# A change to a kernel

A Trainium2 kernel in Tile for eight cores. Each change is traced through the code before it is run; then its result is given, and at the end why.

## The inputs

From the reference program:

~~~python
kernel_name = 'mk_metaformer_d1_conv_nchw384_0df0a3'
~~~

The reference program's inputs, by name, type and shape, before any split over the cores:

~~~text
x: bfloat16 [8, 384, 32, 32]
L0_conv_qkv_w: bfloat16 [384, 1152]
L0_conv_qkv_b: bfloat16 [1152]
L0_conv_proj_w: bfloat16 [384, 384]
L0_conv_proj_b: bfloat16 [384]
L0_conv_mlp_w1: bfloat16 [2, 192]
L0_conv_mlp_b1: bfloat16 [192]
L0_conv_mlp_w2: bfloat16 [192, 8]
L0_conv_mlp_b2: bfloat16 [8]
L0_ffn_W1: bfloat16 [1536, 384]
L0_ffn_b1: bfloat16 [1536]
L0_ffn_W2: bfloat16 [384, 1536]
L0_ffn_b2: bfloat16 [384]
~~~

## The kernel

This version passes the check below. Parts that the changes do not touch are left out, as marked.

~~~python
from contextlib import ExitStack
import ml_dtypes
import numpy as np
import concourse.bass as bass
from concourse import mybir
from concourse.libnrt import PhysicalAddress, get_dma_mask_from_physical, logical_to_physical_core_id
F = mybir.dt.float32
B = mybir.dt.bfloat16
ACT = mybir.ActivationFunctionType
ALU = mybir.AluOpType
AX = mybir.AxisListType
ET = mybir.EngineType
LIM = 127.99999
SHIFT = 60.0
SC = 48.0 ** -0.5
def input_shard_spec():
    return {"x": (("core_a", "core_b", "hbm"), None, None, None)}
def fl(ap):
    return ap.rearrange("p a b -> p (a b)")
def _consts():
    u, cc = np.meshgrid(31.0 - np.arange(63), 31.0 - np.arange(64), indexing="ij")
    rel = np.stack([u.reshape(-1), cc.reshape(-1), np.full(4032, 31.0)]).astype(ml_dtypes.bfloat16)
    return rel
def _group_masks():
    p, m = np.arange(128)[:, None], np.arange(12)[None]
    row = m * 128 + p
    m1 = -np.stack([(row // 307 == g) / (307.0 * 384.0) for g in range(5)], 1)
    m2 = -np.stack([(row[:, :3] // 76 == g) / (76.0 * 1536.0) for g in range(5)], 1)
    return np.concatenate([m1.reshape(128, 60), m2.reshape(128, 15)], 1).astype(np.float32)
def kernel(tc, ins, outs):
# ... lines 31 to 35 left out
    W1, b1, W2, b2 = ins["L0_ffn_W1"], ins["L0_ffn_b1"], ins["L0_ffn_W2"], ins["L0_ffn_b2"]
    egrid = nc.dram_tensor("egrid", [8, 4032], B)
    bgrid = nc.dram_tensor("bgrid", [8, 4032], F)
# ... lines 39 to 43 left out
    with tc.sbuf_pool(name="c", bufs=1) as c, tc.sbuf_pool(name="w", bufs=2) as w, \
# ... lines 45 to 50 left out
        ones = c.tile([128, 128], B, name="ones")
        nc.vector.memset(ones[:], 1.0)
        warm = c.tile([128, 512], B, name="warm")
        nc.vector.memset(warm[:], 1.0)
        rel = ep.tile([128, 4032], B, name="rel")
        w1s = c.tile([128, 192], B, name="w1s")
        for g in range(2):
            nc.sync.dma_start(out=w1s[32 * g:32 * g + 2], in_=mw1[:, :])
            nc.sync.dma_start(out=w1s[32 * g + 2:32 * g + 3], in_=mb1[:].unsqueeze(0))
            nc.gpsimd.dma_start(out=rel[32 * g:32 * g + 3], in_=reld[:, :])
        xt = c.tile([128, 3, 1024], B, name="xt")
        xv = x[0].rearrange("(k p) h w -> p k (h w)", p=128)
# ... lines 63 to 65 left out
        idb = c.tile([128, 128], B, name="idb")
        nc.sync.dma_start(out=idb[:], in_=idbd[:, :])
        w2b = c.tile([128, 3, 8], B, name="w2b")
        nc.vector.memset(w2b[:], 0.0)
        wraw = c.tile([128, 3, 1152], B, name="wraw")
        nc.sync.dma_start(out=wraw[:], in_=qkv_w[:, :].rearrange("(k p) n -> p k n", p=128))
        nc.sync.dma_start(out=w2b[:, 0], in_=mw2[0:128, :])
        nc.sync.dma_start(out=w2b[0:64, 1], in_=mw2[128:192, :])
        nc.sync.dma_start(out=w2b[64:128, 2], in_=mw2[128:192, :])
        bqb = c.tile([128, 8], B, name="bqb")
        nc.vector.memset(bqb[:], 0.0)
        for hh in range(2):
            nc.sync.dma_start(
                out=bqb[hh * 64:hh * 64 + 48, 0:4],
                in_=qkv_b[0:384].rearrange("(j e d) -> e d j", e=2, d=48)[hh])
        idf = c.tile([128, 128], F, name="idf")
        nc.sync.dma_start(out=idf[:], in_=idd[:, :])
        w1t = c.tile([128, 3, 1536], B, name="w1t")
        nc.sync.dma_start_transpose(out=w1t[:], in_=W1[:, :])
        w2t = c.tile([128, 12, 384], B, name="w2t")
        nc.sync.dma_start_transpose(out=w2t[:], in_=W2[:, :])
        for hh in range(2):
            nc.sync.dma_start(
                out=bqb[hh * 64:hh * 64 + 48, 4:8],
                in_=qkv_b[768:1152].rearrange("(j e d) -> e d j", e=2, d=48)[hh])
        small = c.tile([128, 18], B, name="small")
        nc.sync.dma_start(out=small[:, 0:3], in_=proj_b[:].rearrange("(k p) -> p k", p=128))
        nc.sync.dma_start(out=small[:, 3:6], in_=b2[:].rearrange("(k p) -> p k", p=128))
        nc.sync.dma_start(out=small[:, 6:18], in_=b1[:].rearrange("(k p) -> p k", p=128))
        gmk = c.tile([128, 75], F, name="gmk")
        nc.sync.dma_start(out=gmk[:], in_=gmd[:, :])
        b2r = c.tile([1, 384], B, name="b2r")
        nc.sync.dma_start(out=b2r[:], in_=b2[:].unsqueeze(0))
        b1r = c.tile([1, 128], B, name="b1r")
        nc.sync.dma_start(out=b1r[:], in_=b1[1408:1536].unsqueeze(0))
        onesf = c.tile([128, 128], F, name="onesf")
        nc.vector.memset(onesf[:], 1.0)
        mhalf = c.tile([128, 4], F, name="mhalf")
        nc.vector.memset(mhalf[:], -0.5)
        w2f = c.tile([128, 3, 32], F, name="w2f")
        nc.vector.memset(w2f[:], 0.0)
        qT = [c.tile([128, 1024], B, name=f"qT{j}") for j in range(4)]
        kT = [c.tile([128, 1024], B, name=f"kT{j}") for j in range(4)]
        vs = [c.tile([128, 8, 2, 64], B, name=f"vs{j}") for j in range(4)]
        wqk = [c.tile([128, 3, 2, 2, 64], B, name=f"wqk{j}") for j in range(4)]
# ... lines 111 to 113 left out
        wp = c.tile([128, 4, 384], B, name="wp")
        nc.gpsimd.memset(wp[:], 0.0)
        xn = c.tile([128, 3, 1024], B, name="xn", tag="xn")
        hidA = ep.tile([128, 4, 1008], F, name="hidA")
        hidB = ep.tile([128, 2, 1008], F, name="hidB")
        def warmup(ap, n):
            for _ in range(n):
                nc.tensor.matmul(ap, lhsT=ones[:], rhs=warm[:], start=True, stop=True)
        def relmm(i, pre):
            ps = psS.tile([128, 2, 512], F, name="ps", tag="s")
            warmup(ps[:, 0], pre)
            for e in range(1 if i < 4 else 2):
                for m in range(2):
                    g = slice(32 * m, 32 * m + 3)
                    if i < 4:
                        o = i * 1008 + m * 504
                        nc.tensor.matmul(ps[:, m, 0:504], lhsT=w1s[g, 0:128], rhs=rel[g, o:o + 504],
                                         start=True, stop=True)
                    else:
                        o = (2 * e + i - 4) * 1008 + m * 504
                        nc.tensor.matmul(ps[64 * e:64 * e + 64, m, 0:504], lhsT=w1s[g, 128:192],
                                         rhs=rel[g, o:o + 504], start=True, stop=True, skip_group_check=True)
            dst = hidA[:, i] if i < 4 else hidB[:, i - 4]
            nc.scalar.activation(dst.rearrange("p (m f) -> p m f", m=2), ps[:, :, 0:504], ACT.Gelu, scale=1.0 / 31.0)
        gp = []
        def gridmm(kc):
            for m in range(2):
                for q in range(4):
                    hid = hidA[:, q] if kc == 0 else hidB[:, q % 2]
                    nc.tensor.matmul(gp[m][32 * q:32 * q + 32, 0:504], lhsT=w2f[:, 0 if kc == 0 else 1 + q // 2],
                                     rhs=hid[:, m * 504:m * 504 + 504],
                                     start=(kc == 0), stop=(kc == 1), skip_group_check=True)
        def ln_sq(src, n):
            sq = w.tile([128, 3, 512], B, name="sq", tag="sq")
            sl = slice(n * 512, (n + 1) * 512)
            nc.vector.tensor_tensor(sq[:], src[:, :, sl], src[:, :, sl], op=ALU.mult)
            return sq
        def ln_sum(src, n, sq, pool, tag):
            ps = pool.tile([128, 512], F, name="lns", tag=tag)
            for i in range(4):
                for k in range(3):
                    o = n * 512 + i * 128
                    nc.tensor.matmul(ps[:, i:i + 1], lhsT=src[:, k, o:o + 128], rhs=ones[:, 0:1],
                                     start=(k == 0), stop=(k == 2), skip_group_check=True)
            for i in range(4):
                for k in range(3):
                    nc.tensor.matmul(ps[:, 4 + i:5 + i], lhsT=sq[:, k, i * 128:(i + 1) * 128], rhs=ones[:, 0:1],
                                     start=(k == 0), stop=(k == 2), skip_group_check=True)
            return ps
        def ln_small(ps, eps):
            s8 = w.tile([128, 8], F, name="s8", tag="s8")
            nc.vector.tensor_scalar(s8[:], ps[:, 0:8], 1.0 / 384.0, None, op0=ALU.mult)
            hl = w.tile([128, 12], B, name="hl", tag="hl")
            m2 = w.tile([128, 4], F, name="m2", tag="m2")
            nc.vector.tensor_tensor(m2[:], s8[:, 0:4], s8[:, 0:4], op=ALU.mult)
            var = w.tile([128, 4], F, name="var", tag="var")
# ... lines 170 to 175 left out
        def bcol(ap):
            return ap.broadcast_to([128, 128])
        def ln_bm(hl, mb):
            for i in range(4):
                o = mb[:, i * 128:(i + 1) * 128]
                nc.tensor.matmul(o, lhsT=bcol(hl[:, i:i + 1]), rhs=idb[:], start=True, stop=False, skip_group_check=True)
                nc.tensor.matmul(o, lhsT=bcol(hl[:, 4 + i:5 + i]), rhs=idb[:], start=False, stop=True, skip_group_check=True)
        def ln_br(hl, rb):
            for i in range(4):
                nc.tensor.matmul(rb[:, i * 128:(i + 1) * 128], lhsT=bcol(hl[:, 8 + i:9 + i]), rhs=idb[:],
                                 start=True, stop=True, skip_group_check=True)
        def ln_d(src, n, mb):
            d = w.tile([128, 3, 512], B, name="d", tag="d")
            nc.vector.tensor_tensor(d[:], src[:, :, n * 512:(n + 1) * 512], mb.unsqueeze(1).broadcast_to([128, 3, 512]),
                                    op=ALU.subtract)
            return d
        def ln_r(rb, act):
            rs = w.tile([128, 512], B, name="rs", tag="rs")
            if act:
                nc.scalar.activation(rs[:], rb, ACT.Copy)
            else:
                nc.vector.tensor_copy(rs[:], rb)
            return rs
        def ln_m(dst, n, d, rs):
            nc.vector.tensor_tensor(dst[:, :, n * 512:(n + 1) * 512], d[:], rs[:].unsqueeze(1).broadcast_to([128, 3, 512]),
                                    op=ALU.mult)
        def wpad(j):
            for t in range(2):
                nc.gpsimd.tensor_copy(wqk[j][:, :, t, :, 0:48],
                                      wraw[:, :, t * 384 + j * 96:t * 384 + j * 96 + 96].rearrange("p k (e d) -> p k e d", e=2))
        def rev(n):
            hi = 1023 - n * 512
            lo = hi - 512
            return slice(hi, lo if lo >= 0 else None, -1)
        def qk_mm(j, t, n, ps):
            for k in range(3):
                nc.tensor.matmul(ps, lhsT=fl(wqk[j][:, k, t]), rhs=xn[:, k, n * 512:(n + 1) * 512],
                                 start=(k == 0), stop=(k == 2))
        wps = psM.tile([128, 512], F, name="wps", tag="mi")
        warmup(wps[:], 8)
        bqf = c.tile([128, 4], F, name="bqf")
# ... lines 217 to 228 left out
        mb0 = psS.tile([128, 2, 512], F, name="mb0", tag="s")
        warmup(mb0[:, 0], 2)
        ln_bm(hl0, mb0[:, 0])
        br0 = psM.tile([128, 512], F, name="br0", tag="mi")
# ... lines 233 to 239 left out
        gp.append(psV.tile([128, 512], F, name="gp0", tag="pv"))
        gp.append(psM.tile([128, 512], F, name="gp1", tag="mi"))
        gridmm(0)
        mb1 = psS.tile([128, 2, 512], F, name="mb1", tag="s")
        ln_bm(hl1, mb1[:, 0])
        br1 = psS.tile([128, 512], F, name="br1", tag="s")
# ... lines 246 to 250 left out
        kq0 = psS.tile([128, 2, 512], F, name="kq0", tag="s")
        warmup(kq0[:, 0], 1)
        qk_mm(0, 1, 0, kq0[:, 0])
        gm = c.tile([128, 2], F, name="gm")
# ... lines 255 to 258 left out
        tp = psS.tile([128, 2, 512], F, name="tp", tag="s")
        nc.tensor.transpose(tp[0:1, 0, 0:128], gm[:, 0:1], idf[:])
        kq0q = psS.tile([128, 512], F, name="kq0q", tag="s")
# ... lines 262 to 266 left out
        smf = c.tile([128, 18], F, name="smf")
# ... lines 268 to 276 left out
        E = [ea.tile([128, 2, 63, 32], B, name=f"E{j}") for j in range(4)]
        gr = c.tile([1, 32], F, name="gr")
        gz = c.tile([128, 1], F, name="gz")
        gr4 = c.tile([1, 4, 32], F, name="gr4")
        nbias = c.tile([128, 1], F, name="nbias")
        eg = c.tile([128, 2, 504], B, name="eg")
        def gmax():
            nc.vector.tensor_reduce(gr[:], tp[0:1, 0, 0:128].rearrange("p (q h) -> p h q", q=4), AX.X, ALU.max)
            nc.vector.tensor_copy(gr4[:], gr[:].unsqueeze(1).broadcast_to([1, 4, 32]))
            nc.tensor.matmul(tp[:, 1, 0:1], lhsT=fl(gr4[:]), rhs=onesf[0:1, 0:1], start=True, stop=True)
            nc.vector.tensor_scalar(nbias[:], tp[:, 1, 0:1], -1.0, SHIFT, op0=ALU.mult, op1=ALU.add)
            nc.vector.tensor_copy(gz[:], gp[1][:, 503:504])
            qk(0)
            qk(1)
        def egrid_exp():
            for m in range(2):
                nc.scalar.activation(eg[:, m], gp[m][:, 0:504], ACT.Exp, bias=nbias[:, 0:1])
            for q in range(4):
                (nc.sync if q % 2 else nc.gpsimd).dma_start(out=egrid[:, q * 1008:(q + 1) * 1008],
                                                            in_=fl(eg[32 * q:32 * q + 8]))
            for lo, hi in ((16, 32), (32, 60), (0, 16)):
                for e in range(2):
                    for a in range(4):
                        (nc.gpsimd if lo == 16 and e else nc.sync).dma_start(
                            out=E[0][32 * a:32 * a + 32, e, lo:hi],
                            in_=bass.AP(tensor=egrid, offset=e * 4032 + (a + lo) * 64,
                                        ap=[[1, 32], [64, hi - lo], [1, 32]]))
            for j in range(1, 4):
                for a in range(4):
                    nc.sync.dma_start(
                        out=E[j][32 * a:32 * a + 32].rearrange("p e r w -> p (e r) w")[:, 0:123],
                        in_=bass.AP(tensor=egrid, offset=2 * j * 4032 + a * 64, ap=[[1, 32], [64, 123], [1, 32]]))
        def kq1():
            ps = psS.tile([128, 2, 512], F, name="kq1", tag="s")
            qk_mm(0, 1, 1, ps[:, 0])
            qk_mm(0, 0, 1, ps[:, 1])
            nc.vector.tensor_copy(kT[0][:, 512:1024], ps[:, 0])
            nc.vector.tensor_scalar(qT[0][:, rev(1)], ps[:, 1], bqf[:, 0:1], None, op0=ALU.add)
        def mi_tile(pv):
            if pv:
                return psV.tile([128, 512], F, name="mip", tag="pv")
            return psM.tile([128, 512], F, name="mim", tag="mi")
        def q_proj(j, n, pv=False):
            ps = mi_tile(pv)
            qk_mm(j, 0, n, ps[:])
            if pv:
                return lambda: nc.scalar.activation(qT[j][:, rev(n)], ps[:], ACT.Identity, bias=bqf[:, j:j + 1])
            return lambda: nc.vector.tensor_scalar(qT[j][:, rev(n)], ps[:], bqf[:, j:j + 1], None, op0=ALU.add)
        def k_proj(j, n, pv=False):
            ps = mi_tile(pv)
            qk_mm(j, 1, n, ps[:])
            if pv:
                return lambda: nc.scalar.activation(kT[j][:, n * 512:(n + 1) * 512], ps[:], ACT.Copy)
            return lambda: nc.vector.tensor_copy(kT[j][:, n * 512:(n + 1) * 512], ps[:])
        vtile = []
        def v_proj(j, n, pv=False):
            ps = mi_tile(pv)
            for i in range(4):
                kt = 4 * n + i
                for k in range(3):
                    nc.tensor.matmul(ps[:, i * 96:(i + 1) * 96], lhsT=xn[:, k, kt * 128:(kt + 1) * 128],
                                     rhs=wraw[:, k, 768 + j * 96:864 + j * 96], start=(k == 0), stop=(k == 2),
                                     skip_group_check=True)
            vtile[:] = [ps]
            return lambda: nc.vector.tensor_copy(vs[j][:, 4 * n:4 * n + 4, :, 0:48],
                                                 ps[:, 0:384].rearrange("p (t e d) -> p t e d", t=4, e=2))
        oT = [c.tile([128, 1024], B, name=f"oT{j}") for j in range(4)]
        def norm_a(j, n, pv):
            ou = w.tile([128, 512], B, name="ou", tag=f"ou{(2 * j + n) % 2}")
            nc.vector.tensor_copy(ou[:], pv[:])
            return ou
        def norm_b(ou, mi=False, share=None, off=384):
            lp = mi_tile(not mi)[:, 0:8] if share is None else share[:, off:off + 8]
            for q in range(4):
                nc.tensor.matmul(lp[:, 2 * q:2 * q + 2], lhsT=ou[:, q * 128:(q + 1) * 128], rhs=sel[:],
                                 start=True, stop=True, skip_group_check=True)
            return lp
        def norm_c(lp):
            lr = w.tile([128, 8], F, name="lr", tag="lr")
            nc.vector.reciprocal(lr[:], lp)
            lb = w.tile([128, 8], B, name="lb", tag="lb")
            nc.vector.tensor_copy(lb[:], lr[:])
            return lb
        def norm_d(lb, mi=False, to=None):
            rb = mi_tile(not mi) if to is None else to
            for q in range(4):
                for hh in range(2):
                    nc.tensor.matmul(rb[64 * hh:64 * hh + 64, q * 128:(q + 1) * 128],
                                     lhsT=lb[:, 2 * q + hh:2 * q + hh + 1].broadcast_to([128, 64]), rhs=idb[:],
                                     start=True, stop=True, skip_group_check=True)
            return rb
        def norm_e(j, n, rb, ou):
            nc.vector.tensor_tensor(oT[j][:, rev(1 - n)], rb[:], ou[:], op=ALU.mult)
        nq = c.tile([128, 4, 2], F, name="nq")
        nqf = c.tile([128, 2], F, name="nqf")
        chk = c.tile([1, 8], F, name="chk")
        flag = c.tile([1, 1], mybir.dt.int32, name="flag")
        def norms_sq(j, i):
            sq = w.tile([128, 1024], B, name=f"nsq{i}", tag=f"nsq{i}")
            src = (qT, kT)[i][j]
            nc.vector.tensor_tensor(sq[:], src[:], src[:], op=ALU.mult)
            nsq[j, i] = sq
        def norms_mm(j, pv=False):
            ps = mi_tile(pv)
            for i, sq in enumerate([nsq.pop((a, b)) for a in (j, j + 1) for b in range(2)]):
                for b in range(8):
                    o = 16 * i + 2 * b
                    nc.tensor.matmul(ps[:, o:o + 2], lhsT=sq[:, b * 128:(b + 1) * 128], rhs=hsel[:],
                                     start=True, stop=True, skip_group_check=True)
            return lambda: nc.vector.tensor_reduce(
                nq[:, j:j + 2].rearrange("p j i -> p (j i)"), ps[:, 0:64].rearrange("p (i f) -> p i f", i=4), AX.X, ALU.max)
        nsq = {}
        def check_a(pv=False):
# ... lines 390 to 394 left out
            def ev():
                nc.vector.tensor_reduce(chk[:, 0:2], ps[0:1, 0:256].rearrange("p (i f) -> p i f", i=2), AX.X, ALU.max)
                dd = c.tile([1, 8], F, name="dd")
# ... lines 398 to 407 left out
            return ev
        def check_load():
            flagv.append(nc.values_load(flag[:], engines=(ET.PE, ET.Activation, ET.DVE, ET.Pool, ET.SP), min_val=0, max_val=1))
        flagv = []
        nm1 = c.tile([128, 5], F, name="nm1")
        nm2 = c.tile([128, 5], F, name="nm2")
        gms = c.tile([128, 75], F, name="gms")
        def bin_sums(pv=False):
            ps = mi_tile(pv)
            for m in range(12):
# ... lines 418 to 420 left out
            for m in range(3):
                for k in range(12):
                    nc.tensor.matmul(ps[:, 12 + m:13 + m], lhsT=w2t[:, k, m * 128:(m + 1) * 128], rhs=ones[:, 0:1],
                                     start=(k == 0), stop=(k == 11), skip_group_check=True)
            def ev():
                for o, n in ((0, 12), (12, 3)):
                    v = slice(5 * o, 5 * (o + n))
                    nc.vector.tensor_tensor(gms[:, v].rearrange("p (g m) -> p g m", g=5),
                                            gmk[:, v].rearrange("p (g m) -> p g m", g=5),
                                            ps[:, o:o + n].unsqueeze(1).broadcast_to([128, 5, n]), op=ALU.mult)
            return ev
        def bin_means(pv=False):
            ps = mi_tile(pv)
            nc.tensor.matmul(ps[:, 0:75], lhsT=onesf[:], rhs=gms[:], start=True, stop=True)
            def ev():
                nc.vector.tensor_reduce(nm1[:], ps[:, 0:60].rearrange("p (g m) -> p g m", g=5), AX.X, ALU.add)
                nc.vector.tensor_reduce(nm2[:], ps[:, 60:75].rearrange("p (g m) -> p g m", g=5), AX.X, ALU.add)
            return ev
        def bin_apply(wt, g, gs, nm):
            v = wt[:, :, g * gs:(g + 1) * gs]
            nc.scalar.activation(v, v, ACT.Sign, bias=nm[:, g:g + 1])
        def vbias(pv=False):
            ps = mi_tile(pv)
            for m in range(3):
                for j in range(4):
                    nc.tensor.matmul(ps[:, m:m + 1], lhsT=wp[:, j, m * 128:(m + 1) * 128], rhs=bqb[:, 4 + j:5 + j],
                                     start=(j == 0), stop=(j == 3), skip_group_check=True)
            def ev():
                nc.vector.tensor_copy(smf[:], small[:])
                nc.vector.tensor_tensor(pbf, pbf, ps[:, 0:3], op=ALU.add)
            return ev
        t = c.tile([128, 3, 1024], B, name="t")
        tn = c.tile([128, 3, 1024], B, name="tn", tag="xn")
        def proj(n, m):
            ps = psS.tile([128, 512], F, name="psp", tag="s")
            sl = slice(n * 512, (n + 1) * 512)
            nc.tensor.matmul(ps[:], lhsT=idb[:], rhs=xt[:, m, sl], start=True, stop=False)
            for j in range(4):
                nc.tensor.matmul(ps[:], lhsT=wp[:, j, m * 128:(m + 1) * 128], rhs=oT[j][:, sl],
                                 start=False, stop=(j == 3))
            nc.scalar.activation(t[:, m, sl], ps[:], ACT.Identity, bias=pbf[:, m:m + 1])
        def proj_sq(n, m):
            sl = slice(n * 512, (n + 1) * 512)
            if n not in sq2:
                sq2[n] = w.tile([128, 3, 512], B, name="sq", tag="sq")
            nc.vector.tensor_tensor(sq2[n][:, m], t[:, m, sl], t[:, m, sl], op=ALU.mult)
        l2, sq2 = {}, {}
        def ln2_a(n):
            st_ = ln_sum(t, n, sq2[n], psM, "mi")
            l2[n] = ln_small(st_, 1e-5)
        def ln2_b(n):
            mb = psS.tile([128, 2, 512], F, name="mb2", tag="s")
            ln_bm(l2[n], mb[:, 0])
            br = psV.tile([128, 512], F, name="br2", tag="pv")
            ln_br(l2[n], br[:])
            d = ln_d(t, n, mb[:, 0])
            rs = ln_r(br[:], True)
            ln_m(tn, n, d, rs)
        def exact_attention():
            Ef = [E[j][:].rearrange("p e r w -> p (e r w)").bitcast(F) for j in range(4)]
            relx = E[0][:].rearrange("p e r w -> p (e r w)")
            hA = Ef[1][:, 0:1008]
            bgs = Ef[1][:, 1008:2016].rearrange("p (m f) -> p m f", m=2)
            sb = Ef[0][:, 0:1024]
            pe_ = Ef[1][:, 0:1024]
            st_ = w.tile([128, 8], F, name="lr", tag="lr")
            gx = [psV.tile([128, 512], F, name="gx0", tag="pv"), psM.tile([128, 512], F, name="gx1", tag="mi")]
            nc.sync.dma_start(out=relx[0:3], in_=reld[:, :])
            for q in range(4):
                for half in range(2):
                    ch = 128 if half == 0 else 64
                    ps = psS.tile([128, 2, 512], F, name="psx", tag="s")
                    for m in range(2):
                        o = q * 1008 + m * 504
                        nc.tensor.matmul(ps[0:ch, m, 0:504], lhsT=w1s[0:3, half * 128:half * 128 + ch],
                                         rhs=relx[0:3, o:o + 504], start=True, stop=True)
                    nc.scalar.activation(hA[0:ch].rearrange("p (m f) -> p m f", m=2), ps[0:ch, :, 0:504], ACT.Gelu,
                                         scale=1.0 / 31.0)
                    for m in range(2):
                        nc.tensor.matmul(gx[m][32 * q:32 * q + 32, 0:504], lhsT=w2f[0:ch, half],
                                         rhs=hA[0:ch, m * 504:m * 504 + 504], start=(half == 0), stop=(half == 1),
                                         skip_group_check=True)
            for m in range(2):
                nc.vector.tensor_copy(bgs[:, m], gx[m][:, 0:504])
            for q in range(4):
                nc.sync.dma_start(out=bgrid[:, q * 1008:(q + 1) * 1008], in_=fl(bgs[32 * q:32 * q + 8]))
            nc.scalar.preload_act_table_set("natural_log_exp_and_others")
            for h in range(8):
                j, hh = h // 2, h % 2
                r = slice(64 * hh, 64 * hh + 64)
                bw = Ef[2 + h % 2][:, 0:1920].rearrange("p (r w) -> p r w", w=32)
                for a in range(4):
                    nc.sync.dma_start(out=bw[32 * a:32 * a + 32],
                                      in_=bass.AP(tensor=bgrid, offset=h * 4032 + a * 64, ap=[[1, 32], [64, 60], [1, 32]]))
                for qb in range(8):
                    ps = psS.tile([128, 2, 512], F, name="psx", tag="s")
                    for m in range(2):
                        nc.tensor.matmul(ps[:, m], lhsT=qT[j][r, qb * 128:(qb + 1) * 128],
                                         rhs=kT[j][r, m * 512:(m + 1) * 512], start=True, stop=True)
                    nc.vector.scalar_tensor_tensor(sb, in0=fl(ps[:]), scalar=SC, in1=fl(bw[:, 4 * qb:4 * qb + 32]),
                                                   op0=ALU.mult, op1=ALU.add)
                    nc.vector.tensor_reduce(st_[:, 0:1], sb, AX.X, ALU.max)
                    nc.vector.tensor_scalar(st_[:, 1:2], st_[:, 0:1], -1.0, None, op0=ALU.mult)
                    nc.scalar.activation(pe_, sb, ACT.Exp, bias=st_[:, 1:2])
                    nc.vector.tensor_reduce(st_[:, 2:3], pe_, AX.X, ALU.add)
                    nc.vector.reciprocal(st_[:, 3:4], st_[:, 2:3])
                    nc.vector.tensor_scalar(pe_, pe_, st_[:, 3:4], None, op0=ALU.mult)
                    pt_ = psS.tile([128, 2, 512], F, name="ptx", tag="s")
                    for kt in range(8):
                        nc.tensor.transpose(fl(pt_[:])[:, kt * 128:(kt + 1) * 128], pe_[:, kt * 128:(kt + 1) * 128], idf[:])
                    pb = ptp.tile([128, 2, 512], B, name="p")
                    nc.scalar.activation(fl(pb[:]), fl(pt_[:]), ACT.Copy)
                    po = psV.tile([128, 512], F, name="pox", tag="pv")
                    for kt in range(8):
                        nc.tensor.matmul(po[r, 0:128], lhsT=vs[j][:, kt, hh], rhs=fl(pb[:])[:, kt * 128:(kt + 1) * 128], start=(kt == 0), stop=(kt == 7))
                    hi = 1023 - 128 * qb
                    nc.vector.tensor_copy(oT[j][r, hi:(hi - 128 if hi >= 128 else None):-1], po[r, 0:128])
        units = [(j, n, kt) for j in range(4) for n in range(2) for kt in range(8)]
        N = len(units)
        C = N // 2
        fill, dve = {}, {}
        def at(step, f, *a):
            fill.setdefault(step, []).append((f, a))
        def dv(step, f, *a):
            dve.setdefault(step, []).append((f, a))
        at(0, bin_sums)
        at(1, bin_means)
# ... lines 548 to 555 left out
        at(5, vbias, True)
        queue = []
        for j in (2, 3):
            for dl, f, n in ((-1, q_proj, 0), (-1, k_proj, 0), (1 if j == 2 else 0, k_proj, 1), (2 if j == 2 else 0, q_proj, 1), (3, v_proj, 0), (5, v_proj, 1)):
                queue.append((8 * j + dl, 8 * j - 10, f, (j, n)))
        for j, cs in enumerate(((15, 14), (17, 16), (20, 19), (25, 24))):
            for i in range(2):
                dv(cs[i], norms_sq, j, i)
        queue.append((22, 18, norms_mm, (0,)))
        queue.append((26, 26, norms_mm, (2,)))
        queue.append((27, 27, check_a, ()))
        stile, ptile, pvt = {}, {}, {}
        def qk(i):
            j, n, kt = units[i]
            s = psS.tile([128, 2, 512], F, name="s", tag="s")
            qo = 512 * (1 - n)
            for hh in range(2):
                r = slice(64 * hh, 64 * hh + 64)
                nc.tensor.matmul(s[:, hh], lhsT=kT[j][r, kt * 128:(kt + 1) * 128], rhs=qT[j][r, qo:qo + 512],
                                 start=True, stop=True)
            stile[i] = s
        def soft(i):
            p = ptp.tile([128, 2, 512], B, name="p")
            nc.scalar.activation(p[:], stile.pop(i)[:], ACT.Exp, scale=SC)
            ptile[i] = p
        def mult(i):
            j, n, kt = units[i]
            p = ptile[i]
            ro = 4 * kt + 16 * (1 - n)
            ew = E[j][:, :, ro:ro + 16].rearrange("p e a b -> p e (a b)")
            (nc.gpsimd if i % 8 in ((0, 2, 5) if i >= 16 else (0, 4)) and i < N - 5 else nc.vector).tensor_tensor(p[:], p[:], ew, op=ALU.mult)
        def pvm(i):
            j, n, kt = units[i]
            if kt == 0 and (j, n) not in pvt:
                pvt[j, n] = psV.tile([128, 512], F, name="pv", tag="pv")
            pv = pvt[j, n]
            p = ptile.pop(i)
            for hh in range(2):
                nc.tensor.matmul(pv[64 * hh:64 * hh + 64, :], lhsT=vs[j][:, kt, hh], rhs=p[:, hh],
                                 start=(kt == 0), stop=(kt == 7), skip_group_check=True)
# ... lines 596 to 598 left out
        hsel = c.tile([128, 2], B, name="hsel")
# ... lines 600 to 602 left out
        sel = c.tile([128, 2], B, name="sel")
        nc.vector.tensor_copy(sel[:, 0:1], idf[:, 48:49])
        nc.vector.tensor_copy(sel[:, 1:2], idf[:, 112:113])
        MS = 3
        evs, normq, half = [], [], None
        nmul = npv = 0
        mulcy = {}
        cy = 0
        def norm1(j, n, ou, share=None):
            lp = norm_b(ou, True, share)
            return lambda: normq.append((cy + 1, norm2, (j, n, ou, norm_c(lp))))
        def norm2(j, n, ou, lb):
            rb = norm_d(lb, True)
            return lambda: norm_e(j, n, rb, ou)
        def pv_batch():
            nonlocal npv, half
            if npv < N - 8 and npv + 3 in mulcy and mulcy[npv + 3] < cy - 1 + (2 if cy >= C else 0):
                for i in range(npv, npv + 4):
                    pvm(i)
                npv += 4
                j, n, kt = units[npv - 1]
                if kt == 7 and (j, n) != (3, 0):
                    half = (j, n)
        while cy < C or npv < N - 8 or half or queue:
            if cy < C:
                if cy == 0:
                    egrid_exp()
                soft(2 * cy)
                soft(2 * cy + 1)
                if cy == 0:
                    kq1()
                if cy + 1 < C:
                    qk(2 * cy + 2)
                    qk(2 * cy + 3)
            crossed = half is not None
            if half:
                normq.append((cy + 1, norm1, half + (norm_a(*half, pvt.pop(half)),)))
                half = None
            for f in evs:
                f()
            evs = []
            for f, a in dve.pop(cy, []):
                f(*a)
            todo = list(range(nmul, min(N, 2 * cy, nmul + (3 if cy < 12 else 4)))) if cy >= MS else []
            for i in todo:
                mult(i)
                mulcy[i] = cy
            nmul += len(todo)
            if not crossed:
                pv_batch()
            for f, a in fill.pop(cy, []):
                evs.append(f(*a))
            if not evs:
                ready = sorted((q for q in queue if q[1] <= cy), key=lambda q: q[0])
                if normq and normq[0][0] <= cy < C - 1 and not (ready and ready[0][0] <= cy + 1):
                    _, f, a = normq.pop(0)
                    evs.append(f(*a))
                elif ready:
                    queue.remove(ready[0])
                    evs.append(ready[0][2](*ready[0][3]))
                    if normq and normq[0][0] <= cy and ready[0][2] is v_proj and normq[0][1] is norm1:
                        evs.insert(0, norm1(*normq.pop(0)[2], share=vtile[0]))
            if crossed:
                pv_batch()
            cy += 1
        for f in evs:
            f()
        left = [(a[0], a[1], a[2], a[3] if f is norm2 else None) for _, f, a in normq]
        check_load()
        ou0 = norm_a(3, 0, pvt.pop((3, 0)))
        for i in range(nmul, N):
            mult(i)
        for g in range(5):
            bin_apply(w1t, g, 307, nm1)
        sq2[0] = w.tile([128, 3, 512], B, name="sq", tag="sq")
        sq2[1] = w.tile([128, 3, 512], B, name="sq", tag="sq")
        def upto_ln2():
            proj(1, 0)
            ln2_a(0)
            proj(1, 1)
            ln2_b(0)
            proj(1, 2)
            for m in range(3):
                proj_sq(1, m)
        with tc.If(flagv[0] > 0) as cmp_:
            exact_attention()
            for m in range(3):
                proj(0, m)
                proj_sq(0, m)
            upto_ln2()
        with cmp_.Else():
            pvt[3, 1] = psM.tile([128, 512], F, name="pv31", tag="mi")
            for i in range(npv, npv + 4):
                pvm(i)
            left.append((3, 0, ou0, None))
            assert len(left) <= 3
            lps = psV.tile([128, 512], F, name="lps", tag="pv")
            lpa = [None if lb_ is not None else norm_b(o_, share=lps, off=8 * k) for k, (_, _, o_, lb_) in enumerate(left)]
            lba = [left[k][3] if lp_ is None else norm_c(lp_) for k, lp_ in enumerate(lpa)]
            for i in range(npv + 4, N - 2):
                pvm(i)
            for k, (j_, n_, o_, _) in enumerate(left):
                rbs = psS.tile([128, 512], F, name=f"rbs{k}", tag="s")
                norm_e(j_, n_, norm_d(lba[k], to=rbs), o_)
            for i in range(N - 2, N):
                pvm(i)
            ou = norm_a(3, 1, pvt.pop((3, 1)))
            proj(0, 0)
            lb = norm_c(norm_b(ou))
            proj(0, 1)
            proj_sq(0, 0)
            rb = norm_d(lb)
            norm_e(3, 1, rb, ou)
            proj(0, 2)
            proj_sq(0, 1)
            proj_sq(0, 2)
            upto_ln2()
        att.close()
        lt = st.enter_context(tc.sbuf_pool(name="late", bufs=1, reuse_waits="tile"))
        def gscale(mx, tp, tag):
            mx1 = c.tile([128, 1], F, name="mx1" + tag)
            nc.vector.tensor_reduce(mx1[:], mx[:], AX.X, ALU.max)
            nc.tensor.matmul(tp, lhsT=mx1[:, 0:1].broadcast_to([128, 128]), rhs=idf[:], start=True, stop=True)
            g = c.tile([128, 4], F, name="g" + tag)
            nc.vector.tensor_reduce(g[:, 0:1], tp, AX.X, ALU.max)
            nc.vector.tensor_scalar(g[:, 1:2], g[:, 0:1], 1e-5, 1.0 / 128.0, op0=ALU.add, op1=ALU.mult)
            nc.vector.reciprocal(g[:, 2:3], g[:, 1:2])
            return g[:, 2:3]
        y = lt.tile([128, 12, 1024], B, name="y")
        mx = c.tile([128, 24], F, name="mx")
        def ffn1(n, m, i):
            pool, tag = ((psS, "s"), (psS, "s"), (psS, "s"), (psV, "pv"))[i % 4 if i >= 4 else i % 3]
            sl = slice(n * 512, (n + 1) * 512)
            ps = pool.tile([128, 512], F, name="psf", tag=tag)
            last = i == 23
            if last:
                nc.scalar.preload_act_table_set("gelu_and_others")
                nc.tensor.matmul(ps[:], lhsT=b1r[0:1, :], rhs=warm[0:1, :], start=True, stop=False)
            for k in range(3):
                nc.tensor.matmul(ps[:], lhsT=w1t[:, k, m * 128:(m + 1) * 128], rhs=tn[:, k, sl],
                                 start=(k == 0 and not last), stop=(k == 2))
            if not last:
                nc.scalar.activation(y[:, m, sl], ps[:], ACT.Identity, bias=b1f[:, m:m + 1])
            nc.vector.tensor_reduce(mx[:, 12 * n + m:12 * n + m + 1], ps[:] if last else y[:, m, sl], AX.X, ALU.max, apply_absolute_value=True)
            if last:
                nc.scalar.activation(y[:, m, sl], ps[:], ACT.Copy)
        for m in range(4):
            ffn1(0, m, m)
            if m == 1:
                ln2_a(1)
            bin_apply(w2t, m, 76, nm2)
        ln2_b(1)
        ev57 = lt.tile([128, 3, 3072], B, name="ev57")
        def sends(cc, items):
            for arm in tc.SwitchCoreId([ET.Pool], n=512):
                r = arm.logical % 8
                def phys(q):
                    return logical_to_physical_core_id(arm.logical - r + q, arm.node_id_4, trn_type="TRN2")
                dst = phys(0)
                pa = PhysicalAddress.from_phys(dst)
                total = {}
                if all(q != r for q, *_ in items):
                    cc.wait_entry_barrier(synchronizes=[items[0][1]])
                for q, d_ap, s_ap, k in items:
                    mask = get_dma_mask_from_physical(phys(q), dst)
                    total.setdefault(k, [0, []])
                    total[k][0] += bin(mask).count("1")
                    total[k][1].append(d_ap)
                    if q == r:
                        cc.remote_dma(d_ap, s_ap, remote_sem=cc.sems[k], pid=pa.pnc, routing_id=pa.rid,
                                      dma_engine_mask=mask)
                if r == 0:
                    for k, (n, aps) in total.items():
                        cc.wait_inc(cc.sems[k], n, acquire=aps)
        ev = [lt.tile([128, 5, 512], B, name=f"ev{i}") for i in range(6)]
        cc = st.enter_context(tc.collective(replica_groups=[list(range(8))],
                                            shared_outs=[ev57[:]] + [e[:] for e in ev], sems=7))
        sends(cc, [(5 + r, ev57[:, r], fl(t[:]), 6) for r in range(3)])
        for k in tc.Switch({ET.SP: pid}, 8):
            if k == 0:
                for r in range(3):
                    nc.sync.dma_start(out=outs[0][5 + r].rearrange("(k p) h w -> p k (h w)", p=128),
                                      in_=ev57[:, r].rearrange("p (k f) -> p k f", k=3))
        for i in range(4, 24):
            ffn1(i // 12, i % 12, i)
            if i == 8:
                bin_apply(w2t, 4, 76, nm2)
        gt = psS.tile([128, 2, 512], F, name="gt", tag="s")
        accs = [psS.tile([128, 2, 512], F, name=f"acc{o}", tag="s") for o in range(2)]
        acc = [accs[0][:, 0], accs[0][:, 1], accs[1][:, 0], accs[1][:, 1],
               psV.tile([128, 512], F, name="acc2", tag="pv")[:], psM.tile([128, 512], F, name="acc3", tag="mi")[:]]
        warmup(acc[5], 4)
        s1 = gscale(mx, gt[:, 0, 0:128], "1")
        warmup(gt[:, 1], 8)
        for i in range(6):
            nc.tensor.matmul(acc[i], lhsT=b2r[0:1, (i // 2) * 128:(i // 2 + 1) * 128], rhs=warm[0:1, :], start=True, stop=False)
        def ffn2(m, o, n):
            nc.tensor.matmul(acc[2 * o + n], lhsT=w2t[:, m, o * 128:(o + 1) * 128], rhs=y[:, m, n * 512:(n + 1) * 512],
                             start=False, stop=(m == 11))
        for m in range(12):
            for sl in ((slice(0, 512), slice(512, 1024)) if m == 0 else (slice(0, 1024),)):
                nc.scalar.activation(y[:, m, sl], y[:, m, sl], ACT.Gelu, scale=s1)
                nc.vector.tensor_scalar(y[:, m, sl], y[:, m, sl], LIM, None, op0=ALU.min)
            if m < 6:
                for n in range(2):
                    for o in range(3):
                        ffn2(m, o, n)
        pieces = [(o, n) for o in range(3) for n in range(2)]
        z = [lt.tile([128, 512], F, name=f"z{i}") for i in range(6)]
        ob = [tn[:, o, n * 512:(n + 1) * 512] for o, n in pieces]
        mz = c.tile([128, 6], F, name="mz")
        def zev(i):
            nc.vector.tensor_reduce(mz[:, i:i + 1], acc[i], AX.X, ALU.max, apply_absolute_value=True)
            nc.scalar.activation(z[i][:], acc[i], ACT.Copy)
        for i, (o, n) in enumerate(pieces):
            for m in range(6, 12):
                ffn2(m, o, n)
            if i in (1, 3):
                zev(i - 1)
            if i in (1, 3, 4, 5):
                zev(i)
        s2 = gscale(mz, gt[:, 0, 128:256], "2")
        for i, (o, n) in enumerate(pieces):
            nc.vector.tensor_scalar(z[i][:], z[i][:], s2, LIM, op0=ALU.mult, op1=ALU.min)
            nc.vector.scalar_tensor_tensor(ob[i], in0=z[i][:], scalar=-LIM, in1=t[:, o, n * 512:(n + 1) * 512],
                                           op0=ALU.max, op1=ALU.add)
        for grp in ((0, 1), (2, 3), (4, 5)):
            sends(cc, [(r, ev[i][:, r], ob[i], i) for i in grp for r in range(5)])
        for k in tc.Switch({ET.SP: pid}, 8):
            if k == 0:
                for i, (o, n) in enumerate(pieces):
                    nc.sync.dma_start(
                        out=outs[0][0:5, o * 128:(o + 1) * 128].rearrange(
                            "r p h w -> p r (h w)")[:, :, n * 512:(n + 1) * 512],
                        in_=ev[i][:])
~~~

## The check

Each version is built for the chip and then run in the instruction-level simulator with its race detector on. The run must end, and the outputs must be finite and agree with the reference within bounds. A version can fail by a data race, a semaphore race, a deadlock, NaN or inf, wrong values, a read of memory that it has not written, or a refusal by the build. The simulator fills memory that was never written with NaN and refuses most reads of bytes that still belong to an earlier tile. Tile gives a tile its slot at its first write; tiles of one tag take their slots in the order in which the code first writes them, while other ready work may be reordered; a deadlock over slots is found when the kernel is built.

## Change 1, to the kernel above

~~~diff
--- before.py
+++ after.py
@@ -94,10 +94,12 @@
         nc.sync.dma_start(out=small[:, 6:18], in_=b1[:].rearrange("(k p) -> p k", p=128))
         gmk = c.tile([128, 75], F, name="gmk")
         nc.sync.dma_start(out=gmk[:], in_=gmd[:, :])
-        b2r = c.tile([1, 384], B, name="b2r")
-        nc.sync.dma_start(out=b2r[:], in_=b2[:].unsqueeze(0))
-        b1r = c.tile([1, 128], B, name="b1r")
-        nc.sync.dma_start(out=b1r[:], in_=b1[1408:1536].unsqueeze(0))
+        b2r = c.tile([128, 384], B, name="b2r")
+        nc.sync.dma_start(out=b2r[:], in_=b2[:].unsqueeze(0).broadcast_to([128, 384]))
+        b1r = c.tile([128, 128], B, name="b1r")
+        nc.sync.dma_start(out=b1r[:], in_=b1[1408:1536].unsqueeze(0).broadcast_to([128, 128]))
+        nc.gpsimd.tensor_scalar(b2r[:], b2r[:], 1.0 / 128.0, None, op0=ALU.mult)
+        nc.gpsimd.tensor_scalar(b1r[:], b1r[:], 1.0 / 128.0, None, op0=ALU.mult)
         onesf = c.tile([128, 128], F, name="onesf")
         nc.vector.memset(onesf[:], 1.0)
         mhalf = c.tile([128, 4], F, name="mhalf")
@@ -471,7 +473,7 @@
         def ln2_b(n):
             mb = psS.tile([128, 2, 512], F, name="mb2", tag="s")
             ln_bm(l2[n], mb[:, 0])
-            br = psV.tile([128, 512], F, name="br2", tag="pv")
+            br = psM.tile([128, 512], F, name="br2", tag="mi")
             ln_br(l2[n], br[:])
             d = ln_d(t, n, mb[:, 0])
             rs = ln_r(br[:], True)
@@ -484,7 +486,8 @@
             sb = Ef[0][:, 0:1024]
             pe_ = Ef[1][:, 0:1024]
             st_ = w.tile([128, 8], F, name="lr", tag="lr")
-            gx = [psV.tile([128, 512], F, name="gx0", tag="pv"), psM.tile([128, 512], F, name="gx1", tag="mi")]
+            gxt = psS.tile([128, 2, 512], F, name="gx", tag="s")
+            gx = [gxt[:, 0], gxt[:, 1]]
             nc.sync.dma_start(out=relx[0:3], in_=reld[:, :])
             for q in range(4):
                 for half in range(2):
@@ -530,7 +533,7 @@
                         nc.tensor.transpose(fl(pt_[:])[:, kt * 128:(kt + 1) * 128], pe_[:, kt * 128:(kt + 1) * 128], idf[:])
                     pb = ptp.tile([128, 2, 512], B, name="p")
                     nc.scalar.activation(fl(pb[:]), fl(pt_[:]), ACT.Copy)
-                    po = psV.tile([128, 512], F, name="pox", tag="pv")
+                    po = psM.tile([128, 512], F, name="pox", tag="mi")
                     for kt in range(8):
                         nc.tensor.matmul(po[r, 0:128], lhsT=vs[j][:, kt, hh], rhs=fl(pb[:])[:, kt * 128:(kt + 1) * 128], start=(kt == 0), stop=(kt == 7))
                     hi = 1023 - 128 * qb
@@ -623,7 +626,7 @@
                 j, n, kt = units[npv - 1]
                 if kt == 7 and (j, n) != (3, 0):
                     half = (j, n)
-        while cy < C or npv < N - 8 or half or queue:
+        while cy < C:
             if cy < C:
                 if cy == 0:
                     egrid_exp()
@@ -665,22 +668,23 @@
             if crossed:
                 pv_batch()
             cy += 1
+        for i in range(nmul, N):
+            mult(i)
         for f in evs:
             f()
+        if half:
+            normq.append((cy, norm1, half + (norm_a(*half, pvt.pop(half)),)))
+        check_load()
         left = [(a[0], a[1], a[2], a[3] if f is norm2 else None) for _, f, a in normq]
-        check_load()
-        ou0 = norm_a(3, 0, pvt.pop((3, 0)))
-        for i in range(nmul, N):
-            mult(i)
+        assert len(left) <= 2 and N - 16 <= npv <= N - 8
         for g in range(5):
             bin_apply(w1t, g, 307, nm1)
-        sq2[0] = w.tile([128, 3, 512], B, name="sq", tag="sq")
-        sq2[1] = w.tile([128, 3, 512], B, name="sq", tag="sq")
-        def upto_ln2():
+        for n in range(2):
+            sq2[n] = w.tile([128, 3, 512], B, name="sq", tag="sq")
+        def rest():
             proj(1, 0)
-            ln2_a(0)
+            ln2_b(0)
             proj(1, 1)
-            ln2_b(0)
             proj(1, 2)
             for m in range(3):
                 proj_sq(1, m)
@@ -689,34 +693,37 @@
             for m in range(3):
                 proj(0, m)
                 proj_sq(0, m)
-            upto_ln2()
+            ln2_a(0)
+            rest()
         with cmp_.Else():
+            for i in range(npv, N - 8):
+                pvm(i)
+            ou0 = norm_a(3, 0, pvt.pop((3, 0)))
             pvt[3, 1] = psM.tile([128, 512], F, name="pv31", tag="mi")
-            for i in range(npv, npv + 4):
-                pvm(i)
+            pvm(N - 8)
+            pvm(N - 7)
             left.append((3, 0, ou0, None))
-            assert len(left) <= 3
-            lps = psV.tile([128, 512], F, name="lps", tag="pv")
+            lps = psS.tile([128, 512], F, name="lps", tag="s")
             lpa = [None if lb_ is not None else norm_b(o_, share=lps, off=8 * k) for k, (_, _, o_, lb_) in enumerate(left)]
             lba = [left[k][3] if lp_ is None else norm_c(lp_) for k, lp_ in enumerate(lpa)]
-            for i in range(npv + 4, N - 2):
-                pvm(i)
+            pvm(N - 6)
+            pvm(N - 5)
             for k, (j_, n_, o_, _) in enumerate(left):
                 rbs = psS.tile([128, 512], F, name=f"rbs{k}", tag="s")
                 norm_e(j_, n_, norm_d(lba[k], to=rbs), o_)
-            for i in range(N - 2, N):
-                pvm(i)
-            ou = norm_a(3, 1, pvt.pop((3, 1)))
-            proj(0, 0)
-            lb = norm_c(norm_b(ou))
-            proj(0, 1)
-            proj_sq(0, 0)
-            rb = norm_d(lb)
+            pvm(N - 4)
+            pvm(N - 3)
+            for m in range(3):
+                proj(0, m)
+                if m == 0:
+                    pvm(N - 2)
+                    pvm(N - 1)
+                    ou = norm_a(3, 1, pvt.pop((3, 1)))
+                proj_sq(0, m)
+            ln2_a(0)
+            rb = norm_d(norm_c(norm_b(ou, True)), True)
             norm_e(3, 1, rb, ou)
-            proj(0, 2)
-            proj_sq(0, 1)
-            proj_sq(0, 2)
-            upto_ln2()
+            rest()
         att.close()
         lt = st.enter_context(tc.sbuf_pool(name="late", bufs=1, reuse_waits="tile"))
         def gscale(mx, tp, tag):
@@ -737,7 +744,7 @@
             last = i == 23
             if last:
                 nc.scalar.preload_act_table_set("gelu_and_others")
-                nc.tensor.matmul(ps[:], lhsT=b1r[0:1, :], rhs=warm[0:1, :], start=True, stop=False)
+                nc.tensor.matmul(ps[:], lhsT=b1r[:], rhs=warm[:], start=True, stop=False)
             for k in range(3):
                 nc.tensor.matmul(ps[:], lhsT=w1t[:, k, m * 128:(m + 1) * 128], rhs=tn[:, k, sl],
                                  start=(k == 0 and not last), stop=(k == 2))
@@ -774,7 +781,7 @@
                 if r == 0:
                     for k, (n, aps) in total.items():
                         cc.wait_inc(cc.sems[k], n, acquire=aps)
-        ev = [lt.tile([128, 5, 512], B, name=f"ev{i}") for i in range(6)]
+        ev = [lt.tile([128, 4, 512], B, name=f"ev{i}") for i in range(6)]
         cc = st.enter_context(tc.collective(replica_groups=[list(range(8))],
                                             shared_outs=[ev57[:]] + [e[:] for e in ev], sems=7))
         sends(cc, [(5 + r, ev57[:, r], fl(t[:]), 6) for r in range(3)])
@@ -791,11 +798,13 @@
         accs = [psS.tile([128, 2, 512], F, name=f"acc{o}", tag="s") for o in range(2)]
         acc = [accs[0][:, 0], accs[0][:, 1], accs[1][:, 0], accs[1][:, 1],
                psV.tile([128, 512], F, name="acc2", tag="pv")[:], psM.tile([128, 512], F, name="acc3", tag="mi")[:]]
-        warmup(acc[5], 4)
+        def bias2(i):
+            nc.tensor.matmul(acc[i], lhsT=b2r[:, (i // 2) * 128:(i // 2 + 1) * 128], rhs=warm[:], start=True, stop=False)
+        bias2(5)
         s1 = gscale(mx, gt[:, 0, 0:128], "1")
-        warmup(gt[:, 1], 8)
-        for i in range(6):
-            nc.tensor.matmul(acc[i], lhsT=b2r[0:1, (i // 2) * 128:(i // 2 + 1) * 128], rhs=warm[0:1, :], start=True, stop=False)
+        for i in range(5):
+            bias2(i)
+        warmup(gt[:, 1], 2)
         def ffn2(m, o, n):
             nc.tensor.matmul(acc[2 * o + n], lhsT=w2t[:, m, o * 128:(o + 1) * 128], rhs=y[:, m, n * 512:(n + 1) * 512],
                              start=False, stop=(m == 11))
@@ -827,11 +836,11 @@
             nc.vector.scalar_tensor_tensor(ob[i], in0=z[i][:], scalar=-LIM, in1=t[:, o, n * 512:(n + 1) * 512],
                                            op0=ALU.max, op1=ALU.add)
         for grp in ((0, 1), (2, 3), (4, 5)):
-            sends(cc, [(r, ev[i][:, r], ob[i], i) for i in grp for r in range(5)])
+            sends(cc, [(r, ev[i][:, r - 1], ob[i], i) for i in grp for r in range(1, 5)])
         for k in tc.Switch({ET.SP: pid}, 8):
             if k == 0:
-                for i, (o, n) in enumerate(pieces):
-                    nc.sync.dma_start(
-                        out=outs[0][0:5, o * 128:(o + 1) * 128].rearrange(
-                            "r p h w -> p r (h w)")[:, :, n * 512:(n + 1) * 512],
-                        in_=ev[i][:])
+                for own, i in ((1, 0), (1, 1), (0, 0), (1, 2), (0, 1), (1, 3), (1, 4), (0, 2), (1, 5), (0, 3), (0, 4), (0, 5)):
+                    o, n = pieces[i]
+                    rows = slice(0, 1) if own else slice(1, 5)
+                    dst = outs[0][rows, o * 128:(o + 1) * 128].rearrange("r p h w -> p r (h w)")[:, :, n * 512:(n + 1) * 512]
+                    nc.sync.dma_start(out=dst, in_=ob[i].unsqueeze(1) if own else ev[i][:])
~~~

### Trace

1. Hunks in the diff's order.
 a. `b2r`, `b1r` grow to 128 partitions, are loaded by a broadcast DMA and scaled in place by 1/128 on GpSimd.
 b. `ln2_b`: `br` moves from psV "pv" to psM "mi".
 c. `exact_attention`: `gx` becomes one two-bank psS tile; `pox` moves to psM.
 d. The loop condition loses `npv < N - 8 or half or queue`.
 e. After the loop the last mults come earlier, `ou0` moves into Else, and an assert on `left` and `npv` appears.
 f. `rest()` replaces `upto_ln2`; `ln2_a(0)` is called before it.
 g. Else is reordered: `lps` goes to psS, and the last norm's `lp` and `rb` to psM.
 h. `ffn1`'s last bias and `bias2` use K=128 matmuls; the warmups change.
 i. `ev` has 4 rows, sends go from cores 1 to 4, and core 0's rows are stored from `ob`.

2. Bias operands. `lhsT=b2r[:, ...128]` with `rhs=warm[:]` contracts 128 partitions; `nc.vector.memset(warm[:], 1.0)` fills all of them. The sum is 128 · b/128 = b, and 1/128 is a power of two, so normal bf16 values scale exactly. The DMA source repeats with step 0, and the Trainium skill's DMA page permits a repeated source. GpSimd touches only SBUF. A `[1, N]` tile already reserved its bytes on every partition, so space does not grow, and `ev` shrinks. Tile orders DMA, scaling and matmul. Closed.

3. PSUM geometry. The pool lines are left out, but `gt` and two `accs` are live together, each two banks under tag "s", beside one psV and one psM tile: 6+1+1 = 8 banks. At least three "s" slots therefore exist, and psV and psM hold one bank each.

4. Does the shorter loop drop work? N=64, C=32. Mults: cy 3 gives 0..2, cy 4 gives 3..5, cy 5 gives 6..8, cy 6 gives 9..11, and afterwards nmul=2cy. At cy 31 nmul=62. For i≥12, mulcy[i] = i//2+1.

 `pv_batch` needs mulcy[npv+3] < cy-1. Batch b=0 runs at cy 6, b=1 at 7, b=2 at 8, b=3 at 10, then cy=2b+4; b=13 runs at cy 30. So npv=56=N-8 before the loop ends. Unit 55 is (3,0,7), which is excluded from `half`. The (2,1) half arises at b=11, cy 26, and is consumed at 27. Thus `half` is None at the end, and `N - 16 <= npv <= N - 8` holds.

5. Could `queue` still hold `check_a` at cy 32, leaving `flag` unwritten? The fill lines at 548-555 are left out, so the start of the queue cannot be run exactly. Its tail is bound by the kernel's own reads. pvm(48) at cy 28 reads `vs[3]` tiles from `v_proj(3,0)`, with its copy issued as an ev; a passing version therefore issues that v_proj by cy 27. It has deadline 27, and everything with a smaller deadline sorts before it: j=2 projections at 15 to 21, j=3 projections at 23 and 24, `norms_mm` at 22 and 26. `check_a` (27, released 27) sorts before `v_proj(3,1)` (29), which pvm(52..55) at cy 30 needs issued by cy 29. So the queue is empty by cy 29, and the old extra conditions were already false at cy 32. The loop's trips are the same.

6. `left`. The old code asserted at most 3 after appending (3,0); with the same trips that is at most 2 before. The new assert agrees. `left` is built after the final evs, so a norm2 appended by a late norm1 ev is included.

7. Are too many `p` slots held across the If? `exact_attention` needs a ptp slot for `pb`. Live p tiles are 56..63, eight, as before, because npv is still 56. No new p tile is written after the loop outside that branch. Closed.

8. The psV tile of (3,0) is now live into the If, because `ou0 = norm_a(...)` is inside Else. Does the If branch ask for "pv"? `gx` is psS, `pox` psM, `br` psM, and proj and `mb` psS. None does. In Else, `lps` is psS and `norm_b(ou, True)` gives `mi_tile(False)`, psM. Next psV users are `ffn1` at i=7, after the whole conditional. No cycle.

9. psM inside Else: pv31 is written from pvm(56), completed by pvm(63), and read by `norm_a(3, 1, ...)` in the m==0 trip. Then `ln2_a(0)` takes "mi" and `ln_small` evacuates it; then `lp`, read by `norm_c`; `rb`, read by `norm_e`; then `br`, read by `ln_r`. Each reader precedes the next tenant in code and depends on no later tenant. `ln2_a(0)` comes after all three `proj_sq(0, m)`, so its squares and `t` columns are written. In If, `pox` is copied out before `lns` starts.

10. Columns: `norm_e(3,0)` writes `rev(1)`, columns 511..0; `norm_e(3,1)` writes `rev(0)`, 1023..512. `proj(0, m)` reads 0..511 after the `left` loop, and `proj(1, m)` in `rest()` reads 512..1023 after `norm_e(3, 1, rb, ou)`. Both halves are written first. `range(npv, N-8)` is empty, and pvm 56 to 63 are each called exactly once.

11. psS: `lps` is read by every `norm_c` before `rbs`. In the exact branch `gxt` holds one slot while `psx` uses others; three exist. Each m has its own bank, each q its own 32-partition quadrant, so `start=(half == 0)` clears only that quadrant's bits, by the Trainium skill's PSUM page.

12. Later `ln2_b(1)`: `lns` of `ln2_a(1)` is evacuated by `ln_small`, then `br` takes "mi"; `acc[5]` follows. `bias2(5)` starts that bank once, the others start in `range(5)`, and every `ffn2` has start=False. `warmup(gt[:, 1], 2)` uses another bank than the scale in `gt[:, 0]`. No group's bits are cleared by another.

13. Sends: r runs 1..4 into rows 0..3, in bounds. `total` counts masks of just those four senders, and each of them executes `remote_dma` when q == r, so every wait matches its increments. Core 0 is no longer among the senders, so it now calls `wait_entry_barrier` in the three groups as well. Does that hang or leave `ev[1]` uncovered? Core 0 already makes the barrier-then-`wait_inc` sequence in the `ev57` call, where only `items[0][1]` is named among three destinations; cores 5 to 7 already repeat the barrier call in all three groups. The call's internals are not visible, but no form new to this kernel appears. `acquire=aps` still names every row.

14. Stores: the list has own=1 for pieces 0..5 and own=0 for 0..5, twelve distinct entries. `ob[i].unsqueeze(1)` is [128,1,512], matching `rows = slice(0, 1)`; `ev[i][:]` is [128,4,512], matching rows 1..4. Core 0's `ob` is row 0, formerly sent to itself, written by `scalar_tensor_tensor` before the DMA reads it.

15. Weighing: no slot cycle, miscount or unwritten read was found. The riskiest access is core 0's `ev` without a local sender, closed by `cc.wait_inc(cc.sems[k], n, acquire=aps)` with n rebuilt from four items; the repeated barrier remains the residual doubt. The forecast is a pass.

Verdict before the run: it passes the check (chance of passing: 77 in 100).

### Result

The version passed the check.

## Why change 1 passed

A near version deadlocked:

~~~text
concourse.bass_interp.DeadlockException: Deadlock detected!
Tile gx0_1509 (needed by I-1516, InstMatmult from kernel.py::502) is waiting for a slot of tag 'pv' of pool 'pv' (bufs=1); all of that tag's slots are held by pv_1394.
If the tiles on a line above must be live at the same time, raise bufs= for their tag or give some of them another tag.
Core 0, ins I-1517, InstMatmult from kernel.py::502 deadlocked waiting for instruction I-1516, InstMatmult from kernel.py::502 to start in instruction I-1517
Core 0, ins I-1519, InstMatmult from kernel.py::497 deadlocked waiting for instruction I-1517, InstMatmult from kernel.py::502 to start in instruction I-1519
[cut]
~~~

From that version to this one:

~~~diff
--- before.py
+++ after.py
@@ -474,5 +474,5 @@
             mb = psS.tile([128, 2, 512], F, name="mb2", tag="s")
             ln_bm(l2[n], mb[:, 0])
-            br = psV.tile([128, 512], F, name="br2", tag="pv")
+            br = psM.tile([128, 512], F, name="br2", tag="mi")
             ln_br(l2[n], br[:])
             d = ln_d(t, n, mb[:, 0])
@@ -487,5 +487,6 @@
             pe_ = Ef[1][:, 0:1024]
             st_ = w.tile([128, 8], F, name="lr", tag="lr")
-            gx = [psV.tile([128, 512], F, name="gx0", tag="pv"), psM.tile([128, 512], F, name="gx1", tag="mi")]
+            gxt = psS.tile([128, 2, 512], F, name="gx", tag="s")
+            gx = [gxt[:, 0], gxt[:, 1]]
             nc.sync.dma_start(out=relx[0:3], in_=reld[:, :])
             for q in range(4):
@@ -533,5 +534,5 @@
                     pb = ptp.tile([128, 2, 512], B, name="p")
                     nc.scalar.activation(fl(pb[:]), fl(pt_[:]), ACT.Copy)
-                    po = psV.tile([128, 512], F, name="pox", tag="pv")
+                    po = psM.tile([128, 512], F, name="pox", tag="mi")
                     for kt in range(8):
                         nc.tensor.matmul(po[r, 0:128], lhsT=vs[j][:, kt, hh], rhs=fl(pb[:])[:, kt * 128:(kt + 1) * 128], start=(kt == 0), stop=(kt == 7))
@@ -689,6 +690,4 @@
                 proj_sq(1, m)
         with tc.If(flagv[0] > 0) as cmp_:
-            if (3, 0) in pvt:
-                norm_a(3, 0, pvt[3, 0])
             exact_attention()
             for m in range(3):
@@ -705,5 +704,5 @@
             pvm(N - 7)
             left.append((3, 0, ou0, None))
-            lps = psV.tile([128, 512], F, name="lps", tag="pv")
+            lps = psS.tile([128, 512], F, name="lps", tag="s")
             lpa = [None if lb_ is not None else norm_b(o_, share=lps, off=8 * k) for k, (_, _, o_, lb_) in enumerate(left)]
             lba = [left[k][3] if lp_ is None else norm_c(lp_) for k, lp_ in enumerate(lpa)]
@@ -723,5 +722,5 @@
                 proj_sq(0, m)
             ln2_a(0)
-            rb = norm_d(norm_c(norm_b(ou)))
+            rb = norm_d(norm_c(norm_b(ou, True)), True)
             norm_e(3, 1, rb, ou)
             rest()
~~~

The likeliest break was the one-slot tag "pv" across the If. The `(3, 0)` accumulator is still unread there, because `ou0 = norm_a(3, 0, pvt.pop((3, 0)))` now stands in the Else, after the If arm in program order.

What keeps the If arm right is that no tile of it takes "pv": `gxt` is `psS`, `po` is `psM`, and `br` in `ln2_b`, reached through `rest()`, is `psM`.

The near version still had `gx0`, `pox` and `br2` on "pv". Its message says `gx0_1509` waits for a slot "of pool 'pv' (bufs=1)" held by `pv_1394`, likely the `(3, 0)` tile, as the name matches `name="pv"`. Its extra `norm_a(3, 0, pvt[3, 0])` in the If did not free the slot. Likely the release waits for every accessor, the Else's read included, and that read comes after the arm that needs the slot. `pox` and `br2` would likely have met the same wait; not run.

In the kernel before the change, the `(3, 0)` accumulator was copied into `ou0` before the If, so the slot was free and both arms could use "pv".

The deciding rule, that a tag's slot is reusable only after its holder's readers, is Tile's; the message shows only the waiting tile and the holder. The deadlock is found while building, so it says nothing about the chip.

The trace in hindsight. Step 8 decided it: it asks whether the If branch wants "pv" while the `(3, 0)` tile is live and finds that none of its tiles does. The recount agrees: `npv` reaches 56 at `cy` 30, 62 mults are issued by `cy` 31, and the first `psV` user in `ffn1` is `i` = 7.

Step 5 could not run the left-out `at(...)` lines and rested on the earlier kernel passing. Step 3's slot counts rested on the later tiles, as the pool lines are not printed; the message confirms bufs=1 for "pv". Step 7's spare `p` slot was taken from the earlier kernel.

The pass settles, for the simulator, step 13's doubt about core 0's repeated `wait_entry_barrier`.

To carry over. When the last read of a PSUM tile of a one-slot tag moves from before an If into its Else, check that nothing in the If arm, called functions included, takes a slot of that tile's tag; a copy of the read in the If arm did not free it here.
